# A change to a kernel

A Trainium2 kernel in raw Bass. Each change is traced through the code before it is run; then its result is given, and at the end why.

## The inputs

From the reference program:

~~~python
kernel_name = 'mk_flamingo_gated_d1_seqx_r4_6e78ff'
~~~

The reference program's inputs, by name, type and shape:

~~~text
x: float32 [16, 256, 512]
ctx_512: float32 [16, 256, 128]
g_xattn: float32 [1]
g_ffn: float32 [1]
L0_xattn_Wq: float32 [512, 512]
L0_xattn_Wkv_expand: float32 [1024, 128]
L0_xattn_Wout: float32 [512, 512]
L0_ffn_w_gate_up: float32 [2816, 512]
L0_ffn_w_down: float32 [512, 1408]
~~~

## The kernel

This version passes the check below. Parts that the changes do not touch are left out, as marked.

~~~python
from contextlib import ExitStack
import concourse.bass as bass
from concourse import mybir
F32 = mybir.dt.float32
F32R = mybir.dt.float32r
BF16 = mybir.dt.bfloat16
ALU = mybir.AluOpType
ACT = mybir.ActivationFunctionType
AX = mybir.AxisListType
P = 128
HD = 32
BLOCKS = 4
DMA = 16
ROUND = 12582912.0
QMAX = 127.0
QEPS = 1e-8
LNEPS = 1e-5
MASKED = -1e37
LOWEST = -3e38
def wait_for(eng, sem, count):
    if isinstance(count, int) and count <= 0:
        return
    eng.wait_ge(sem, count)
def stand_alone(eng, passed):
    eng.sem_inc(passed, 1)
def gated_block(nc, x, ctxT, g_xattn, g_ffn, WqT, WkvT, WoT, w1, w2, out):
    B, S, H = x.shape
    L = ctxT.shape[0]
    I = w2.shape[1]
    ST = S // P
    KH = H // P
    NHEAD = H // HD
    GROUPS = NHEAD // BLOCKS
    PAIRS = NHEAD // 2
    CAUSAL = S + P
    NT = B * ST
    W1T = 2 * I // P
    IT = I // P
    SCALE = float(HD) ** -0.5
    assert L == P and ST == 2 and KH == 4 and GROUPS == 4 and 2 * H <= 1024
    CHUNKS = [(0, 512), (512, 512), (1024, I - 1024)]
    HALVES = [(0, 6), (6, IT - 6)]
    MOVES = 3 * BLOCKS
    x1_scratch = nc.dram_tensor("x1_scratch", (NT, P, H), F32, kind="Internal").ap()
    xq_scratch = nc.dram_tensor("xq_scratch", (NT, P, H), BF16, kind="Internal").ap()
    w1_scratch = nc.dram_tensor("w1_scratch", (P, KH, 2 * I), BF16, kind="Internal").ap()
    w2_scratch = nc.dram_tensor("w2_scratch", (P, IT, H), BF16, kind="Internal").ap()
    with ExitStack() as top:
        def place(stack):
            return lambda name, shape, dt: stack.enter_context(nc.sbuf_tensor(name, shape, dt))
        def sem(name):
            return top.enter_context(nc.semaphore(name))
        keep = place(top)
        psum = top.enter_context(nc.psum_tensor("psum", [P, 8, 512], F32))
        def bank16(k):
            return psum[:, k, :].bitcast(BF16)
        passed = {n: sem(n + "_passed") for n in ("sp", "pool", "dve")}
# ... lines 58 to 75 left out
        lo_rows = inA("lo_rows", [P, 1], F32)
# ... lines 77 to 79 left out
        WB = 4
# ... lines 81 to 108 left out
        ROWS = [(n, H) for n in range(W1T)] + [(W1T + n, I) for n in range(KH)]
        PARTS = [[(0, KH)] if w == H else HALVES for _, w in ROWS]
        PART0 = [sum(len(p) for p in PARTS[:n]) for n in range(len(ROWS) + 1)]
        with nc.Block() as block:
# ... lines 113 to 172 left out
            def _(act):
                for k, (name, hi, raw) in enumerate((("wq", wq_hi, wraw), ("wkv", wkv_hi, wkvraw), ("wo", wo_hi, woraw))):
                    act.wait_ge(s_w[name], DMA)
                    act.activation(hi[:], raw[:], ACT.Copy).then_inc(s_hi, 1)
                act.wait_ge(s_w["g"], 2 * DMA)
                act.activation(gates[:], graw[:], ACT.Tanh).then_inc(s_gate, 1)
                for n, w in ROWS:
                    act.wait_ge(s_rinv, n + 1)
                    wait_for(act, s_rint, n + 1 - WB)
                    act.activation(wmag[:, n % WB, 0:w], wrow[:, n % WB, 0:w], ACT.Identity,
                                   scale=winv[:, n % WB:n % WB + 1], bias=round_bias[:, 0:1]).then_inc(s_rmag, 1)
            @block.vector
            def _(dve):
# ... lines 186 to 201 left out
                for n, w in ROWS:
# ... lines 203 to 209 left out
                    wait_for(dve, s_rmag, n + 1 - WB)
                    dve.reciprocal(winv[:, n % WB:n % WB + 1], w_scale[:, n:n + 1]).then_inc(s_rinv, 1)
                    if n >= WB - 1:
                        copy_out(n + 1 - WB)
# ... lines 214 to 216 left out
            def _(pe):
                pe.wait_ge(s_id16, 1)
                for n, w in ROWS:
                    pe.wait_ge(s_rint, n + 1)
                    for k, (j0, nj) in enumerate(PARTS[n]):
                        part = PART0[n] + k
                        wait_for(pe, s_rTc, part - 3)
                        for j in range(nj):
                            last = pe.transpose(bank16(part % 4)[:, j * P:(j + 1) * P],
                                                wint[:, n % WB, (j0 + j) * P:(j0 + j + 1) * P], ident16[:])
                        last.then_inc(s_rT, 1)
# ... lines 228 to 234 left out
        q_hi = inA("q_hi", [P, KH, S], F32R)
        q_lo = inA("q_lo", [P, KH, S], F32R)
        k_hi = inA("k_hi", [P, KH, S], F32R)
        k_lo = inA("k_lo", [P, KH, S], F32R)
        qs = inA("qs", [P, 2, NHEAD, S], F32R)
# ... lines 240 to 249 left out
        rec = inA("rec", [P, S], F32)
        rec_hi = inA("rec_hi", [P, S], F32R)
        rec2 = inA("rec2", [P, S], F32R)
# ... lines 253 to 256 left out
        xqT = inA("xqT", [P, ST, KH, P], BF16)
        st1 = inA("st1", [P, ST, 6], F32)
        mv1 = inA("mv1", [P, ST, 2], F32)
        ve1 = inA("ve1", [P, ST], F32)
        rs1 = inA("rs1", [P, ST], F32)
        nb1 = inA("nb1", [P, ST], F32)
        st2 = inA("st2", [P, ST, 6], F32)
        mv2 = inA("mv2", [P, ST, 2], F32)
        ve2 = inA("ve2", [P, ST], F32)
        rs2 = inA("rs2", [P, ST], F32)
        nb2 = inA("nb2", [P, ST], F32)
# ... lines 268 to 273 left out
            t_lo max_done nm_hi nm_lo on_done o_lo q_lo k_lo x1_done xt_copied rec_done rec_hi rec_split
            st1 mv1 st2 mv2 am2 sx2 sxk ri2
            c_hi c_split sel_done ve1 rs1 nb1 ve2 rs2 nb2 xm_done xq_done""".split()
        s = {n: sem("a_" + n) for n in names}
        def present(batch):
            return not isinstance(batch, int) or 0 <= batch < B
        WORK = [("K", 0, 1), ("K", 1, 1), ("BC", 0, -1), ("BC", 1, -1), ("Q", 0, 1), ("Q", 1, 1), ("O", 0, -1),
                ("O", 1, -1), ("V", 0, 1), ("V", 1, 1), ("T", 0, 2), ("T", 1, 2), ("XT", 0, -1), ("XT", 1, -1)]
        FREED = {"T": "t_lo", "BC": "on_done", "Q": "q_lo", "K": "k_lo", "O": "x1_done", "V": "v_copied",
                 "XT": "xt_copied"}
        def work_bank(pe, b, what, t):
            i = [w[:2] for w in WORK].index((what, t))
            at, slot = i, b
            while True:
                at -= 2
                if at < 0:
                    at, slot = at + len(WORK), slot - 1
                    if isinstance(slot, int) and slot < -3:
                        break
                w, k, d = WORK[at]
                if present(slot + d):
                    wait_for(pe, s[FREED[w]], 2 * (slot + d) + k + 1)
                    break
            return 6 + i % 2
        LOOP = (3, 13)
        def run_slots(eng, slot):
            for b in range(-3, LOOP[0]):
                slot(b, b % 2, b // 2)
            with eng.Fori(0, (LOOP[1] - LOOP[0]) // 2) as i:
                for d in range(2):
                    slot(2 * i + LOOP[0] + d, (LOOP[0] + d) % 2, i + (LOOP[0] + d) // 2)
            for b in range(LOOP[1], B + 1):
                slot(b, b % 2, b // 2)
        x_tok = x.rearrange("b (t p) h -> b p t h", p=P)
        c_bat = ctxT.rearrange("l (b s) -> b l s", s=S)
        x1_bat = x1_scratch.rearrange("(b t) p h -> b p t h", t=ST)
        xq_bat = xq_scratch.rearrange("(b t) p h -> b p t h", t=ST)
        with nc.Block() as block:
            @block.sync
            def _(sp):
                def spread_heads(hi, lo, dst, order, moved, sem_hi, sem_lo, batch, par):
                    for part in sorted(set(order)):
                        src, ready = ((hi, sem_hi), (lo, sem_lo))[part]
                        sp.wait_ge(ready, 2 * batch + 2)
                        for piece in [k for k in range(3) if order[k] == part]:
                            for j in range(BLOCKS):
                                sp.dma_start(dst[HD * piece:HD * (piece + 1), par, GROUPS * j:GROUPS * (j + 1), :].bitcast(F32),
                                             src[HD * j:HD * (j + 1), :, :].bitcast(F32)).then_inc(moved, DMA)
                def slot(b, par, turn):
                    nb, tb = b + 1, b - 1
                    if present(b + 3):
                        wait_for(sp, s["t_done"], 2 * (b + 2))
                        sp.dma_start(xln[:, 1 - par], x_tok[b + 3]).then_inc(s[f"x_loaded{1 - par}"], DMA)
                    if present(nb):
                        wait_for(sp, s["st_done"], PAIRS * (nb - 1))
                        stand_alone(sp, passed["sp"])
                        spread_heads(k_hi, k_lo, ks, (0, 1, 0), s["k_moved"], s["k_hi"], s["k_lo"], nb, 1 - par)
                        spread_heads(q_hi, q_lo, qs, (0, 0, 1), s["q_moved"], s["q_hi"], s["q_lo"], nb, 1 - par)
                    if present(tb):
                        sp.wait_ge(s["x1_done"], 2 * tb + 2)
                        sp.dma_start(x1_bat[tb], x1[:]).then_inc(s["x1_stored"], DMA)
                    if present(b):
                        wait_for(sp, s["x1_done"], 2 * b)
                        sp.dma_start(xres[:], x_tok[b]).then_inc(s["xres_loaded"], DMA)
                    if present(b + 3):
                        wait_for(sp, s["c_split"], b + 3)
                        stand_alone(sp, passed["sp"])
                        sp.dma_start(craw[:], c_bat[b + 3]).then_inc(s["c_loaded"], DMA)
                    if present(tb):
                        sp.wait_ge(s["xt_copied"], 2 * tb + 2)
                        stand_alone(sp, passed["sp"])
                        sp.dma_start(xq_bat[tb], xqT[:].rearrange("p t k c -> p t (k c)")).then_inc(s["xq_stored"], DMA)
                run_slots(sp, slot)
                sp.wait_ge(s["x1_stored"], DMA * B)
                sp.wait_ge(s["xq_stored"], DMA * B)
            @block.gpsimd
            def _(pool):
                def rsqrt(mv, ve, rs, nb, n, t, count):
                    pool.wait_ge(s["mv" + n], count)
                    stand_alone(pool, passed["pool"])
                    pool.tensor_scalar(ve[:, t:t + 1], mv[:, t, 1:2], 1.0, LNEPS, ALU.mult, ALU.add).then_inc(s["ve" + n], 1)
                    pool.wait_ge(s["ve" + n], count)
                    pool.tensor_tensor(rs[:, t:t + 1], ve[:, t:t + 1], neg_half[:], ALU.pow).then_inc(s["rs" + n], 1)
                    pool.wait_ge(s["rs" + n], count)
                    stand_alone(pool, passed["pool"])
                    pool.tensor_scalar(nb[:, t:t + 1], mv[:, t, 0:1], rs[:, t:t + 1], -1.0, ALU.mult, ALU.mult).then_inc(s["nb" + n], 1)
                def slot(b, par, turn):
                    tb = b - 1
                    def select(pair):
                        if present(b):
                            pool.wait_ge(s["exp_done"], PAIRS * b + pair + 1)
                            stand_alone(pool, passed["pool"])
                            blk = prob[:, (pair // 2) % 2, pair % 2, 0:2, :, :].rearrange("p k h q -> p (k h) q")
                            pool.affine_select(out=blk, in_=blk, compare_op=ALU.is_ge, fill=0.0, base=0,
                                               pattern=[[0, 4], [1, P]], channel_multiplier=-1).then_inc(s["sel_done"], 1)
                    def quantise(t):
                        if present(tb):
                            pool.wait_ge(s["ri2"], 2 * tb + t + 1)
                            stand_alone(pool, passed["pool"])
                            pool.tensor_scalar(xn2[:, t, :], xn2[:, t, :], ri2[:, t:t + 1], ROUND,
                                               ALU.mult, ALU.add).then_inc(s["xm_done"], 1)
                            pool.wait_ge(s["xm_done"], 2 * tb + t + 1)
                            wait_for(pool, s["xt_done"], 2 * tb)
                            stand_alone(pool, passed["pool"])
                            pool.tensor_scalar(xq[:, t, :], xn2[:, t, :], 1.0, -ROUND,
                                               ALU.mult, ALU.add).then_inc(s["xq_done"], 1)
                    if present(tb):
                        for k in range(2):
                            pool.wait_ge(s["o_hi"], 2 * tb + k + 1)
                            wait_for(pool, s["o_done"], 2 * tb)
                            pool.tensor_tensor(o_lo[:, 2 * k:2 * k + 2, :], u[:, 2 * k:2 * k + 2, :],
                                               o_hi[:, 2 * k:2 * k + 2, :].bitcast(F32), ALU.subtract).then_inc(s["o_lo"], 1)
                    if present(b + 2):
                        wait_for(pool, s["xh_done"], 2 * (b + 2))
                        for t in range(ST):
                            rsqrt(mv1, ve1, rs1, nb1, "1", t, 2 * (b + 2) + t + 1)
                    select(0)
                    select(1)
                    if present(tb):
                        wait_for(pool, s["xn2_done"], 2 * tb)
                        rsqrt(mv2, ve2, rs2, nb2, "2", 0, 2 * tb + 1)
                        rsqrt(mv2, ve2, rs2, nb2, "2", 1, 2 * tb + 2)
                    select(2)
                    select(3)
                    quantise(0)
                    select(4)
                    select(5)
                    if present(b + 2):
                        pool.wait_ge(s["c_loaded"], DMA * (b + 3))
                        wait_for(pool, s["v_done"], 2 * (b + 2))
                        stand_alone(pool, passed["pool"])
                        pool.tensor_scalar(c_hi[:], craw[:], 1.0, 0.0, ALU.mult, ALU.add).then_inc(s["c_hi"], 1)
                        pool.wait_ge(s["c_hi"], b + 3)
                        pool.tensor_tensor(c_lo[:], craw[:], c_hi[:].bitcast(F32), ALU.subtract).then_inc(s["c_split"], 1)
                    quantise(1)
                    select(6)
                    select(7)
                run_slots(pool, slot)
            @block.scalar
            def _(act):
                def slot(b, par, turn):
                    nb, tb = b + 1, b - 1
                    def high(name, hi, m):
                        if present(nb):
                            act.wait_ge(s[name + "_done"], 2 * nb + m + 1)
                            wait_for(act, s[name + "_moved"], DMA * MOVES * nb)
                            act.activation(hi[:, 2 * m:2 * m + 2, :],
                                           psum[:, 6 + m, :].rearrange("p (g c) -> p g c", c=S), ACT.Copy).then_inc(s[name + "_hi"], 1)
                    high("k", k_hi, 0)
                    high("k", k_hi, 1)
                    if present(tb):
                        for k in range(2):
                            act.wait_ge(s["on_done"], 2 * tb + k + 1)
                            wait_for(act, s["o_done"], 2 * tb)
                            act.activation(o_hi[:, 2 * k:2 * k + 2, :], u[:, 2 * k:2 * k + 2, :], ACT.Copy).then_inc(s["o_hi"], 1)
                    high("q", q_hi, 0)
                    high("q", q_hi, 1)
                    if present(b):
                        act.wait_ge(s["mt_done"], b + 1)
                        wait_for(act, s["m_moved"], 2 * DMA * b)
                        act.activation(nmT[:], psum[0:2 * NHEAD, 0, 0:S], ACT.Copy).then_inc(s["mt_copied"], 1)
                        act.wait_ge(s["mt_copied"], b + 1)
                        wait_for(act, s["st_done"], PAIRS * (b - 1))
                        for part in range(2):
                            act.dma_start(qs[3 * HD + part:3 * HD + part + 1, par, :, :].bitcast(F32),
                                          nmT[NHEAD * part:NHEAD * (part + 1), :].bitcast(F32)).then_inc(s["m_moved"], DMA)
                    def values(t):
                        if present(nb):
                            act.wait_ge(s["v_done"], 2 * nb + t + 1)
                            wait_for(act, s["pv_done"], GROUPS * (nb - 1))
                            act.activation(v[:, 1 - par, t, :], psum[:, 6 + t, :], ACT.Copy).then_inc(s["v_copied"], 1)
                    def norm1(t):
                        if present(b + 2):
                            act.wait_ge(s["nb1"], 2 * (b + 2) + t + 1)
                            act.activation(xln[:, par, t, :], xln[:, par, t, :], ACT.Identity, scale=rs1[:, t:t + 1],
                                           bias=nb1[:, t:t + 1]).then_inc(s["xh_done"], 1)
                    def high_t(t):
                        if present(b + 2):
                            act.wait_ge(s["t_done"], 2 * (b + 2) + t + 1)
                            wait_for(act, s["q_done"], 2 * (b + 2))
                            act.activation(xT_hi[:, :, t * P:(t + 1) * P],
                                           psum[:, 6 + t, :].rearrange("p (k c) -> p k c", c=P), ACT.Copy).then_inc(s["t_hi"], 1)
                    def norm2(t):
                        if present(tb):
                            act.wait_ge(s["nb2"], 2 * tb + t + 1)
                            wait_for(act, s["xq_done"], 2 * tb)
                            act.activation(xn2[:, t, :], x1[:, t, :], ACT.Identity, scale=rs2[:, t:t + 1],
                                           bias=nb2[:, t:t + 1]).then_inc(s["xn2_done"], 1)
                    def exps(pair):
                        if present(b):
                            g = pair // 2
                            act.wait_ge(s["st_done"], PAIRS * b + pair + 1)
                            wait_for(act, s["pv_done"], GROUPS * b + g - 1)
                            bank = 2 * (pair % 2)
                            act.activation(prob[:, g % 2, pair % 2].rearrange("p k h q -> p h k q"),
                                           psum[:, bank:bank + 2, 0:CAUSAL].rearrange("p h (k q) -> p h k q", q=P), ACT.Exp,
                                           scale=SCALE).then_inc(s["exp_done"], 1)
                    def copy_u(g):
                        if present(b):
                            act.wait_ge(s["pv_done"], GROUPS * b + g + 1)
                            wait_for(act, s["o_lo"], 2 * b)
                            act.activation(u[:, g, :], psum[:, 4, 0:S], ACT.Copy).then_inc(s["u_copied"], 1)
                    norm1(0)
                    norm1(1)
                    exps(0)
                    exps(1)
                    values(0)
                    values(1)
                    norm2(0)
                    exps(2)
                    high_t(0)
                    exps(3)
                    norm2(1)
                    copy_u(0)
                    exps(4)
                    high_t(1)
                    exps(5)
                    copy_u(1)
                    exps(6)
                    exps(7)
                    copy_u(2)
                    copy_u(3)
                run_slots(act, slot)
            @block.vector
            def _(dve):
                dve.memset(ks[3 * HD:3 * HD + 2, :, :, :].bitcast(F32), 1.0).then_inc(s["ones_set"], 1)
                def slot(b, par, turn):
                    nb, tb = b + 1, b - 1
                    def maxima(first):
                        if present(b):
                            for h in range(first, first + 4):
                                for t in range(ST):
                                    n = 2 * h + t
                                    if t == 0:
                                        dve.wait_ge(s["s_done"], NHEAD * b + h + 1)
                                    wait_for(dve, s["max_done"], 2 * NHEAD * b + n - 3)
                                    stand_alone(dve, passed["dve"])
                                    cols = slice(0, P) if t == 0 else slice(P, CAUSAL)
                                    m = mask[:, P:S] if t == 0 else mask[:]
                                    w = P if t == 0 else S
                                    dve.tensor_tensor_reduce(junk[:, n % 4, 0:w], psum[:, h % 4, cols], m, 1.0, LOWEST,
                                                             ALU.add, ALU.max, mx[:, par, t, h:h + 1]).then_inc(s["max_done"], 1)
                    def split(name, batch, lo, hi, bank, m):
                        if present(batch):
                            dve.wait_ge(s[name + "_hi"], 2 * batch + m + 1)
                            dve.tensor_tensor(lo, bank, hi.bitcast(F32), ALU.subtract).then_inc(s[name + "_lo"], 1)
                    def split_qk(name, lo, hi, m):
                        if present(nb):
                            wait_for(dve, s[name + "_moved"], DMA * MOVES * nb)
                            split(name, nb, lo[:, 2 * m:2 * m + 2, :], hi[:, 2 * m:2 * m + 2, :],
                                  psum[:, 6 + m, :].rearrange("p (g c) -> p g c", c=S), m)
                    def split_t(t):
                        if present(b + 2):
                            wait_for(dve, s["q_done"], 2 * (b + 2))
                            split("t", b + 2, xT_lo[:, :, t * P:(t + 1) * P], xT_hi[:, :, t * P:(t + 1) * P],
                                  psum[:, 6 + t, :].rearrange("p (k c) -> p k c", c=P), t)
                    def normalise(k):
                        if present(tb):
                            dve.wait_ge(s["bc_done"], 2 * tb + k + 1)
                            dve.wait_ge(s["u_copied"], GROUPS * tb + 2 * k + 2)
                            uu = u[:, 2 * k:2 * k + 2, :].rearrange("p g c -> p (g c)")
                            dve.tensor_tensor(uu, psum[:, 6 + k, :], uu, ALU.mult).then_inc(s["on_done"], 1)
                    maxima(0)
                    split_qk("k", k_lo, k_hi, 0)
                    maxima(4)
                    split_qk("k", k_lo, k_hi, 1)
                    normalise(0)
                    normalise(1)
                    maxima(8)
                    split_qk("q", q_lo, q_hi, 0)
                    maxima(12)
                    if present(b):
                        dve.wait_ge(s["max_done"], 2 * NHEAD * (b + 1))
                        wait_for(dve, s["mt_done"], b)
                        dve.tensor_scalar(nm[:, :, 0, :], mx[:, par, :, :], -1.0, None, ALU.mult).then_inc(s["nm_hi"], 1)
                        dve.wait_ge(s["nm_hi"], b + 1)
                        dve.scalar_tensor_tensor(out=nm[:, :, 1, :], in0=mx[:, par, :, :], scalar=-1.0,
                                                 in1=nm[:, :, 0, :].bitcast(F32), op0=ALU.mult,
                                                 op1=ALU.subtract).then_inc(s["nm_lo"], 1)
                    split_qk("q", q_lo, q_hi, 1)
                    if present(b + 2):
                        dve.wait_ge(s[f"x_loaded{par}"], DMA * (turn + 2))
                        for t in range(ST):
                            dve.bn_stats(st1[:, t, :], xln[:, par, t, :]).then_inc(s["st1"], 1)
                            dve.wait_ge(s["st1"], 2 * (b + 2) + t + 1)
                            wait_for(dve, s["nb1"], 2 * (b + 2))
                            stand_alone(dve, passed["dve"])
                            dve.bn_aggr(mv1[:, t, :], st1[:, t, :]).then_inc(s["mv1"], 1)
                    def residual(t):
                        if present(tb):
                            bank = 6 + t
                            dve.wait_ge(s["o_done"], 2 * tb + t + 1)
                            dve.wait_ge(s["xres_loaded"], DMA * (tb + 1))
                            wait_for(dve, s["x1_stored"], DMA * tb)
                            wait_for(dve, s["xn2_done"], 2 * tb)
                            dve.scalar_tensor_tensor(out=x1[:, t, :], in0=psum[:, bank, :], scalar=gates[:, 0:1],
                                                     in1=xres[:, t, :], op0=ALU.mult, op1=ALU.add).then_inc(s["x1_done"], 1)
                            dve.wait_ge(s["x1_done"], 2 * tb + t + 1)
                            dve.bn_stats(st2[:, t, :], x1[:, t, :]).then_inc(s["st2"], 1)
                            dve.wait_ge(s["st2"], 2 * tb + t + 1)
                            wait_for(dve, s["nb2"], 2 * tb)
                            stand_alone(dve, passed["dve"])
                            dve.bn_aggr(mv2[:, t, :], st2[:, t, :]).then_inc(s["mv2"], 1)
                    def step(t):
                        if present(tb):
                            n = 2 * tb + t + 1
                            dve.wait_ge(s["xn2_done"], n)
                            dve.tensor_reduce(am2[:, t:t + 1], xn2[:, t, :], AX.X, ALU.max,
                                              apply_absolute_value=True).then_inc(s["am2"], 1)
                            dve.wait_ge(s["am2"], n)
                            wait_for(dve, s["xm_done"], 2 * tb)
                            dve.tensor_scalar(sx2[:, t:t + 1], am2[:, t:t + 1], 1.0 / QMAX, QEPS,
                                              ALU.mult, ALU.max).then_inc(s["sx2"], 1)
                            dve.wait_ge(s["sx2"], n)
                            dve.reciprocal(ri2[:, t:t + 1], sx2[:, t:t + 1]).then_inc(s["ri2"], 1)
                            tile = 2 * tb + t
                            at = x_scale[:, tile, :] if isinstance(tile, int) else x_scale[:, bass.ds(tile, 1), :]
                            dve.tensor_copy(at[..., 0:1], sx2[:, t:t + 1]).then_inc(s["sxk"], 1)
                            dve.tensor_scalar(at[..., 1:2], sx2[:, t:t + 1], 1.0 / QMAX, None, ALU.mult).then_inc(s["sxk"], 1)
                    residual(0)
                    residual(1)
                    step(0)
                    split_t(0)
                    step(1)
                    split_t(1)
                    if present(tb):
                        for t in range(ST):
                            dve.wait_ge(s["xt_done"], 2 * tb + t + 1)
                            wait_for(dve, s["xq_stored"], DMA * tb)
                            dve.tensor_copy(xqT[:, t, :, :].rearrange("p k c -> p (k c)"), bank16(6 + t)[:, 0:H]).then_inc(s["xt_copied"], 1)
                    if present(b):
                        dve.wait_ge(s["pv_done"], GROUPS * (b + 1))
                        wait_for(dve, s["rec_split"], b)
                        dve.reciprocal(rec[:], psum[:, 5, 0:S]).then_inc(s["rec_done"], 1)
                        dve.wait_ge(s["rec_done"], b + 1)
                        dve.tensor_copy(rec_hi[:], rec[:]).then_inc(s["rec_hi"], 1)
                        dve.wait_ge(s["rec_hi"], b + 1)
                        wait_for(dve, s["bc_done"], 2 * b)
                        dve.scalar_tensor_tensor(out=rec2[:], in0=rec_hi[:].bitcast(F32), scalar=lo_rows[:, 0:1],
                                                 in1=rec[:], op0=ALU.mult, op1=ALU.add).then_inc(s["rec_split"], 1)
                run_slots(dve, slot)
            @block.tensor
            def _(pe):
                def product(acc, terms, first=True):
                    for n, (lhsT, rhs) in enumerate(terms):
                        last = pe.matmul(acc, lhsT, rhs, start=(n == 0), stop=(n == len(terms) - 1))
                    return last
                pe.wait_ge(s["ones_set"], 1)
                def slot(b, par, turn):
                    nb, tb = b + 1, b - 1
                    def transposed(t):
                        if present(b + 2):
                            pe.wait_ge(s["xh_done"], 2 * (b + 2) + t + 1)
                            bank = work_bank(pe, b, "T", t)
                            for k in range(KH):
# ... lines 629 to 631 left out
                    def scores(first):
                        if present(b):
                            if first == 0:
                                pe.wait_ge(s["q_moved"], DMA * MOVES * (b + 1))
                                pe.wait_ge(s["k_moved"], DMA * MOVES * (b + 1))
                            for h in range(first, first + 4):
                                if h >= 4:
                                    pe.wait_ge(s["max_done"], 2 * (NHEAD * b + h - 3))
                                else:
                                    wait_for(pe, s["exp_done"], PAIRS * b - (1 if h < 2 else 0))
                                K = 3 * HD
                                pe.matmul(psum[:, h % 4, 0:P], qs[0:K, par, h, 0:P], ks[0:K, par, h, 0:P],
                                          start=True, stop=True)
                                pe.matmul(psum[:, h % 4, P:CAUSAL], qs[0:K, par, h, P:S], ks[0:K, par, h, 0:S],
                                          start=True, stop=True).then_inc(s["s_done"], 1)
                    def broadcast(k):
                        if present(tb):
                            pe.wait_ge(s["rec_split"], tb + 1)
                            bank = work_bank(pe, b, "BC", k)
                            for g in (2 * k, 2 * k + 1):
                                last = pe.matmul(psum[:, bank, (g % 2) * S:(g % 2 + 1) * S], spread[:, g, :], rec2[:],
                                                 start=True, stop=True)
                            last.then_inc(s["bc_done"], 1)
                    def project(name, m):
                        if present(nb):
                            bank = work_bank(pe, b, name, m)
                            if name == "Q":
                                pe.wait_ge(s["t_lo"], 2 * nb + 2)
                            else:
                                pe.wait_ge(s["c_split"], nb + 1)
                            for g in (2 * m, 2 * m + 1):
                                o = slice(g * P, (g + 1) * P)
                                acc = psum[:, bank, (g % 2) * S:(g % 2 + 1) * S]
                                if name == "Q":
                                    terms = [(w[:, k, o], xx[:, k, :]) for k in range(KH)
                                             for w, xx in ((wq_hi, xT_hi), (wq_lo, xT_hi), (wq_hi, xT_lo))]
                                else:
                                    terms = [(w[:, o], cc[:]) for w, cc in ((wkv_hi, c_hi), (wkv_lo, c_hi), (wkv_hi, c_lo))]
                                last = product(acc, terms)
                            last.then_inc(s[name.lower() + "_done"], 1)
                    def values(t):
                        if present(nb):
                            bank = work_bank(pe, b, "V", t)
                            o = slice(t * P, (t + 1) * P)
                            product(psum[:, bank, :], [(cc[:, o], w[:, H:2 * H]) for cc, w in
                                                       ((c_hi, wkv_hi), (c_lo, wkv_hi), (c_hi, wkv_lo))]).then_inc(s["v_done"], 1)
                    def output(t):
                        if present(tb):
                            pe.wait_ge(s["o_lo"], 2 * tb + 2)
                            bank = work_bank(pe, b, "O", t)
                            o = slice(t * P, (t + 1) * P)
                            product(psum[:, bank, :], [(oo[:, g, o], w[:, g, :]) for g in range(GROUPS) for oo, w in
                                                       ((o_hi, wo_hi), (o_lo, wo_hi), (o_hi, wo_lo))]).then_inc(s["o_done"], 1)
                    def score_pair(pair):
                        if not present(b):
                            return
                        g, j = pair // 2, 2 * (pair % 2)
                        if pair >= 2:
                            pe.wait_ge(s["exp_done"], PAIRS * b + pair - 1)
                        K = 3 * HD + 2
                        for d in range(2):
                            h, bank = GROUPS * (j + d) + g, 2 * (pair % 2) + d
                            early = psum[:, bank, 0:CAUSAL].rearrange("p (k q) -> p k q", q=P)[:, 0:3:2, :]
                            pe.matmul(early, ks[0:K, par, h, 0:P], qs[0:K, par, h, 0:S].rearrange("p (k q) -> p k q", q=P),
                                      start=True, stop=True)
                            last = pe.matmul(psum[:, bank, P:S], ks[0:K, par, h, P:S], qs[0:K, par, h, P:S],
                                             start=True, stop=True)
                        last.then_inc(s["st_done"], 1)
                    def weigh(g):
                        if not present(b):
                            return
                        pe.wait_ge(s["sel_done"], PAIRS * b + 2 * g + 2)
                        if g == 0:
                            pe.wait_ge(s["v_copied"], 2 * b + 2)
                            wait_for(pe, s["rec_done"], b)
                        wait_for(pe, s["u_copied"], GROUPS * b + g)
                        for bank, k in ((4, 0), (4, 1), (5, 0), (5, 1)):
                            for j in range(BLOCKS):
                                rows = slice(HD * j, HD * (j + 1))
                                head = slice(g * P + HD * j, g * P + HD * (j + 1))
                                lhsT = v[:, par, k, head] if bank == 4 else one_in_4[:, g, :]
                                rhs = prob[:, g % 2, j // 2, 0:3:2, j % 2, :] if k == 0 else prob[:, g % 2, j // 2, 1, j % 2, :]
                                start = k == 0 and (bank == 4 or g == 0)
                                acc = psum[rows, bank, k * P:S]
                                if k == 0:
                                    acc = acc.rearrange("p (k q) -> p k q", q=P)
                                last = pe.matmul(acc, lhsT, rhs, start=start, stop=(k == 1),
                                                 tile_position=(0, HD * j), skip_group_check=True)
                        last.then_inc(s["pv_done"], 1)
                    def transposed_q(t):
                        if present(tb):
                            pe.wait_ge(s["xq_done"], 2 * tb + t + 1)
                            bank = work_bank(pe, b, "XT", t)
                            for k in range(KH):
                                last = pe.transpose(bank16(bank)[:, k * P:(k + 1) * P], xq[:, t, k * P:(k + 1) * P], ident16[:])
                            last.then_inc(s["xt_done"], 1)
                    scores(0)
                    project("K", 0)
                    scores(4)
                    project("K", 1)
                    broadcast(0)
                    broadcast(1)
                    scores(8)
                    project("Q", 0)
                    scores(12)
                    project("Q", 1)
                    if present(b):
                        pe.wait_ge(s["nm_lo"], b + 1)
                        for t in range(ST):
                            last = pe.transpose(psum[0:2 * NHEAD, 0, t * P:(t + 1) * P],
                                                nm[:, t, :, :].rearrange("p a h -> p (a h)").bitcast(F32), ident[:])
                        last.then_inc(s["mt_done"], 1)
                    output(0)
                    output(1)
                    if present(b):
                        pe.wait_ge(s["m_moved"], 2 * DMA * (b + 1))
                    score_pair(0)
                    score_pair(1)
                    values(0)
                    values(1)
                    score_pair(2)
                    transposed(0)
                    score_pair(3)
                    weigh(0)
                    score_pair(4)
                    transposed(1)
                    score_pair(5)
                    weigh(1)
                    score_pair(6)
                    score_pair(7)
                    weigh(2)
                    transposed_q(0)
                    transposed_q(1)
                    weigh(3)
                run_slots(pe, slot)
        stage_a.close()
        inB = place(top)
        w1q = inB("w1q", [P, KH, 2 * I], BF16)
        w2q = inB("w2q", [P, IT, H], BF16)
# ... lines 771 to 788 left out
        def is_tile(t):
            return not isinstance(t, int) or 0 <= t < NT
        FLOOP = (8, NT - 4)
# ... lines 792 to 801 left out
        NW = W1T + KH
        NSTEPS = -(-NW // 4) + (1 if W1T % 4 else 0)
        with nc.Block() as block:
            @block.sync
            def _(sp):
                sp.dma_start(w1q[:], w1_scratch).then_inc(f["w1_loaded"], DMA)
                sp.dma_start(w2q[:], w2_scratch).then_inc(f["w2_loaded"], DMA)
                def load_x(t, r):
                    sp.dma_start(xqb[:, r].rearrange("p k c -> p (k c)"), xq_scratch[t]).then_inc(f[f"x_loaded{r}"], DMA)
                for t in range(2):
                    load_x(t, t)
                def slot(t, r, turn, lap):
                    if is_tile(t + 2):
                        wait_for(sp, f["gu_done"], 6 * (t - 1))
                        stand_alone(sp, passed["sp"])
                        load_x(t + 2, (r + 2) % 4)
                    if is_tile(t - 3):
                        wait_for(sp, f["out_done"], t - 4)
                        stand_alone(sp, passed["sp"])
                        sp.dma_start(x1b[:, (r - 3) % 2], x1_scratch[t - 3]).then_inc(f[f"x1_loaded{(r - 3) % 2}"], DMA)
                    if is_tile(t - 4):
                        sp.wait_ge(f["out_done"], t - 3)
                        sp.dma_start(out_tiles[t - 4], y[:, r % 2]).then_inc(f[f"stored{r % 2}"], DMA)
                run_tiles(sp, slot)
                for p in range(2):
                    sp.wait_ge(f[f"stored{p}"], DMA * NT // 2)
# ... lines 828 to 983 left out
def kernel(x, ctx_512, g_xattn, g_ffn, L0_xattn_Wq, L0_xattn_Wkv_expand, L0_xattn_Wout, L0_ffn_w_gate_up,
# ... lines 985 to 1002 left out
    args = [nc.dram_tensor(n, a.shape, mybir.dt.from_np(a.dtype), kind="ExternalInput").ap()
            for n, a in arrays.items()]
    out = nc.dram_tensor("out_dram", x.shape, F32, kind="ExternalOutput").ap()
# ... lines 1006 to 1009 left out
~~~

## The check

Each version is built for the chip and then run in the instruction-level simulator with its race detector on. The run must end, and the outputs must be finite and agree with the reference within bounds. A version can fail by a data race, a semaphore race, a deadlock, NaN or inf, wrong values, a read of memory that it has not written, or a refusal by the build. The simulator fills memory that was never written with NaN and refuses most reads of bytes that still belong to an earlier tile.

## Change 1, to the kernel above

~~~diff
--- before.py
+++ after.py
@@ -277,8 +277,8 @@
         s = {n: sem("a_" + n) for n in names}
         def present(batch):
             return not isinstance(batch, int) or 0 <= batch < B
-        WORK = [("K", 0, 1), ("K", 1, 1), ("BC", 0, -1), ("BC", 1, -1), ("Q", 0, 1), ("Q", 1, 1), ("O", 0, -1),
-                ("O", 1, -1), ("V", 0, 1), ("V", 1, 1), ("T", 0, 2), ("T", 1, 2), ("XT", 0, -1), ("XT", 1, -1)]
+        WORK = [("K", 0, 1), ("K", 1, 1), ("BC", 0, -1), ("BC", 1, -1), ("XT", 0, -2), ("XT", 1, -2), ("V", 0, 1),
+                ("V", 1, 1), ("O", 0, -1), ("O", 1, -1), ("Q", 0, 1), ("Q", 1, 1), ("T", 0, 2), ("T", 1, 2)]
         FREED = {"T": "t_lo", "BC": "on_done", "Q": "q_lo", "K": "k_lo", "O": "x1_done", "V": "v_copied",
                  "XT": "xt_copied"}
         def work_bank(pe, b, what, t):
@@ -302,7 +302,7 @@
             with eng.Fori(0, (LOOP[1] - LOOP[0]) // 2) as i:
                 for d in range(2):
                     slot(2 * i + LOOP[0] + d, (LOOP[0] + d) % 2, i + (LOOP[0] + d) // 2)
-            for b in range(LOOP[1], B + 1):
+            for b in range(LOOP[1], B + 2):
                 slot(b, b % 2, b // 2)
         x_tok = x.rearrange("b (t p) h -> b p t h", p=P)
         c_bat = ctxT.rearrange("l (b s) -> b l s", s=S)
@@ -328,21 +328,22 @@
                         wait_for(sp, s["st_done"], PAIRS * (nb - 1))
                         stand_alone(sp, passed["sp"])
                         spread_heads(k_hi, k_lo, ks, (0, 1, 0), s["k_moved"], s["k_hi"], s["k_lo"], nb, 1 - par)
-                        spread_heads(q_hi, q_lo, qs, (0, 0, 1), s["q_moved"], s["q_hi"], s["q_lo"], nb, 1 - par)
+                    if present(b - 2):
+                        sp.wait_ge(s["xt_copied"], 2 * (b - 2) + 2)
+                        stand_alone(sp, passed["sp"])
+                        sp.dma_start(xq_bat[b - 2], xqT[:].rearrange("p t k c -> p t (k c)")).then_inc(s["xq_stored"], DMA)
                     if present(tb):
                         sp.wait_ge(s["x1_done"], 2 * tb + 2)
                         sp.dma_start(x1_bat[tb], x1[:]).then_inc(s["x1_stored"], DMA)
                     if present(b):
                         wait_for(sp, s["x1_done"], 2 * b)
                         sp.dma_start(xres[:], x_tok[b]).then_inc(s["xres_loaded"], DMA)
+                    if present(nb):
+                        spread_heads(q_hi, q_lo, qs, (0, 0, 1), s["q_moved"], s["q_hi"], s["q_lo"], nb, 1 - par)
                     if present(b + 3):
                         wait_for(sp, s["c_split"], b + 3)
                         stand_alone(sp, passed["sp"])
                         sp.dma_start(craw[:], c_bat[b + 3]).then_inc(s["c_loaded"], DMA)
-                    if present(tb):
-                        sp.wait_ge(s["xt_copied"], 2 * tb + 2)
-                        stand_alone(sp, passed["sp"])
-                        sp.dma_start(xq_bat[tb], xqT[:].rearrange("p t k c -> p t (k c)")).then_inc(s["xq_stored"], DMA)
                 run_slots(sp, slot)
                 sp.wait_ge(s["x1_stored"], DMA * B)
                 sp.wait_ge(s["xq_stored"], DMA * B)
@@ -384,30 +385,28 @@
                             pool.tensor_tensor(o_lo[:, 2 * k:2 * k + 2, :], u[:, 2 * k:2 * k + 2, :],
                                                o_hi[:, 2 * k:2 * k + 2, :].bitcast(F32), ALU.subtract).then_inc(s["o_lo"], 1)
                     if present(b + 2):
-                        wait_for(pool, s["xh_done"], 2 * (b + 2))
-                        for t in range(ST):
-                            rsqrt(mv1, ve1, rs1, nb1, "1", t, 2 * (b + 2) + t + 1)
-                    select(0)
-                    select(1)
-                    if present(tb):
-                        wait_for(pool, s["xn2_done"], 2 * tb)
-                        rsqrt(mv2, ve2, rs2, nb2, "2", 0, 2 * tb + 1)
-                        rsqrt(mv2, ve2, rs2, nb2, "2", 1, 2 * tb + 2)
-                    select(2)
-                    select(3)
-                    quantise(0)
-                    select(4)
-                    select(5)
-                    if present(b + 2):
                         pool.wait_ge(s["c_loaded"], DMA * (b + 3))
                         wait_for(pool, s["v_done"], 2 * (b + 2))
                         stand_alone(pool, passed["pool"])
                         pool.tensor_scalar(c_hi[:], craw[:], 1.0, 0.0, ALU.mult, ALU.add).then_inc(s["c_hi"], 1)
                         pool.wait_ge(s["c_hi"], b + 3)
                         pool.tensor_tensor(c_lo[:], craw[:], c_hi[:].bitcast(F32), ALU.subtract).then_inc(s["c_split"], 1)
+                        wait_for(pool, s["xh_done"], 2 * (b + 2))
+                        for t in range(ST):
+                            rsqrt(mv1, ve1, rs1, nb1, "1", t, 2 * (b + 2) + t + 1)
+                    if present(tb):
+                        wait_for(pool, s["xn2_done"], 2 * tb)
+                        rsqrt(mv2, ve2, rs2, nb2, "2", 0, 2 * tb + 1)
+                    select(0)
+                    select(1)
+                    if present(tb):
+                        rsqrt(mv2, ve2, rs2, nb2, "2", 1, 2 * tb + 2)
+                    select(2)
+                    select(3)
+                    quantise(0)
+                    for pair in range(4, PAIRS):
+                        select(pair)
                     quantise(1)
-                    select(6)
-                    select(7)
                 run_slots(pool, slot)
             @block.scalar
             def _(act):
@@ -426,8 +425,17 @@
                             act.wait_ge(s["on_done"], 2 * tb + k + 1)
                             wait_for(act, s["o_done"], 2 * tb)
                             act.activation(o_hi[:, 2 * k:2 * k + 2, :], u[:, 2 * k:2 * k + 2, :], ACT.Copy).then_inc(s["o_hi"], 1)
-                    high("q", q_hi, 0)
-                    high("q", q_hi, 1)
+                    if present(b - 2):
+                        for t in range(ST):
+                            act.wait_ge(s["xt_done"], 2 * (b - 2) + t + 1)
+                            wait_for(act, s["xq_stored"], DMA * (b - 2))
+                            act.activation(xqT[:, t, :, :].rearrange("p k c -> p (k c)"), bank16(6 + t)[:, 0:H],
+                                           ACT.Copy).then_inc(s["xt_copied"], 1)
+                    if present(nb):
+                        for t in range(ST):
+                            act.wait_ge(s["v_done"], 2 * nb + t + 1)
+                            wait_for(act, s["pv_done"], GROUPS * (nb - 1))
+                            act.activation(v[:, 1 - par, t, :], psum[:, 6 + t, :], ACT.Copy).then_inc(s["v_copied"], 1)
                     if present(b):
                         act.wait_ge(s["mt_done"], b + 1)
                         wait_for(act, s["m_moved"], 2 * DMA * b)
@@ -437,11 +445,6 @@
                         for part in range(2):
                             act.dma_start(qs[3 * HD + part:3 * HD + part + 1, par, :, :].bitcast(F32),
                                           nmT[NHEAD * part:NHEAD * (part + 1), :].bitcast(F32)).then_inc(s["m_moved"], DMA)
-                    def values(t):
-                        if present(nb):
-                            act.wait_ge(s["v_done"], 2 * nb + t + 1)
-                            wait_for(act, s["pv_done"], GROUPS * (nb - 1))
-                            act.activation(v[:, 1 - par, t, :], psum[:, 6 + t, :], ACT.Copy).then_inc(s["v_copied"], 1)
                     def norm1(t):
                         if present(b + 2):
                             act.wait_ge(s["nb1"], 2 * (b + 2) + t + 1)
@@ -474,20 +477,20 @@
                             wait_for(act, s["o_lo"], 2 * b)
                             act.activation(u[:, g, :], psum[:, 4, 0:S], ACT.Copy).then_inc(s["u_copied"], 1)
                     norm1(0)
+                    high("q", q_hi, 0)
                     norm1(1)
                     exps(0)
                     exps(1)
-                    values(0)
-                    values(1)
-                    norm2(0)
+                    high("q", q_hi, 1)
                     exps(2)
                     high_t(0)
                     exps(3)
-                    norm2(1)
+                    norm2(0)
                     copy_u(0)
                     exps(4)
                     high_t(1)
                     exps(5)
+                    norm2(1)
                     copy_u(1)
                     exps(6)
                     exps(7)
@@ -534,13 +537,24 @@
                             uu = u[:, 2 * k:2 * k + 2, :].rearrange("p g c -> p (g c)")
                             dve.tensor_tensor(uu, psum[:, 6 + k, :], uu, ALU.mult).then_inc(s["on_done"], 1)
                     maxima(0)
+                    if present(tb):
+                        dve.wait_ge(s["pv_done"], GROUPS * b)
+                        wait_for(dve, s["rec_split"], tb)
+                        dve.reciprocal(rec[:], psum[:, 5, 0:S]).then_inc(s["rec_done"], 1)
                     split_qk("k", k_lo, k_hi, 0)
+                    if present(tb):
+                        dve.wait_ge(s["rec_done"], b)
+                        dve.tensor_copy(rec_hi[:], rec[:]).then_inc(s["rec_hi"], 1)
                     maxima(4)
+                    if present(tb):
+                        dve.wait_ge(s["rec_hi"], b)
+                        wait_for(dve, s["bc_done"], 2 * tb)
+                        dve.scalar_tensor_tensor(out=rec2[:], in0=rec_hi[:].bitcast(F32), scalar=lo_rows[:, 0:1],
+                                                 in1=rec[:], op0=ALU.mult, op1=ALU.add).then_inc(s["rec_split"], 1)
                     split_qk("k", k_lo, k_hi, 1)
+                    maxima(8)
                     normalise(0)
                     normalise(1)
-                    maxima(8)
-                    split_qk("q", q_lo, q_hi, 0)
                     maxima(12)
                     if present(b):
                         dve.wait_ge(s["max_done"], 2 * NHEAD * (b + 1))
@@ -550,7 +564,6 @@
                         dve.scalar_tensor_tensor(out=nm[:, :, 1, :], in0=mx[:, par, :, :], scalar=-1.0,
                                                  in1=nm[:, :, 0, :].bitcast(F32), op0=ALU.mult,
                                                  op1=ALU.subtract).then_inc(s["nm_lo"], 1)
-                    split_qk("q", q_lo, q_hi, 1)
                     if present(b + 2):
                         dve.wait_ge(s[f"x_loaded{par}"], DMA * (turn + 2))
                         for t in range(ST):
@@ -591,26 +604,13 @@
                             dve.tensor_copy(at[..., 0:1], sx2[:, t:t + 1]).then_inc(s["sxk"], 1)
                             dve.tensor_scalar(at[..., 1:2], sx2[:, t:t + 1], 1.0 / QMAX, None, ALU.mult).then_inc(s["sxk"], 1)
                     residual(0)
+                    split_qk("q", q_lo, q_hi, 0)
                     residual(1)
+                    split_qk("q", q_lo, q_hi, 1)
+                    split_t(0)
                     step(0)
-                    split_t(0)
+                    split_t(1)
                     step(1)
-                    split_t(1)
-                    if present(tb):
-                        for t in range(ST):
-                            dve.wait_ge(s["xt_done"], 2 * tb + t + 1)
-                            wait_for(dve, s["xq_stored"], DMA * tb)
-                            dve.tensor_copy(xqT[:, t, :, :].rearrange("p k c -> p (k c)"), bank16(6 + t)[:, 0:H]).then_inc(s["xt_copied"], 1)
-                    if present(b):
-                        dve.wait_ge(s["pv_done"], GROUPS * (b + 1))
-                        wait_for(dve, s["rec_split"], b)
-                        dve.reciprocal(rec[:], psum[:, 5, 0:S]).then_inc(s["rec_done"], 1)
-                        dve.wait_ge(s["rec_done"], b + 1)
-                        dve.tensor_copy(rec_hi[:], rec[:]).then_inc(s["rec_hi"], 1)
-                        dve.wait_ge(s["rec_hi"], b + 1)
-                        wait_for(dve, s["bc_done"], 2 * b)
-                        dve.scalar_tensor_tensor(out=rec2[:], in0=rec_hi[:].bitcast(F32), scalar=lo_rows[:, 0:1],
-                                                 in1=rec[:], op0=ALU.mult, op1=ALU.add).then_inc(s["rec_split"], 1)
                 run_slots(dve, slot)
             @block.tensor
             def _(pe):
@@ -719,8 +719,8 @@
                                                  tile_position=(0, HD * j), skip_group_check=True)
                         last.then_inc(s["pv_done"], 1)
                     def transposed_q(t):
-                        if present(tb):
-                            pe.wait_ge(s["xq_done"], 2 * tb + t + 1)
+                        if present(b - 2):
+                            pe.wait_ge(s["xq_done"], 2 * (b - 2) + t + 1)
                             bank = work_bank(pe, b, "XT", t)
                             for k in range(KH):
                                 last = pe.transpose(bank16(bank)[:, k * P:(k + 1) * P], xq[:, t, k * P:(k + 1) * P], ident16[:])
@@ -731,24 +731,26 @@
                     project("K", 1)
                     broadcast(0)
                     broadcast(1)
+                    transposed_q(0)
+                    transposed_q(1)
                     scores(8)
-                    project("Q", 0)
+                    values(0)
+                    values(1)
                     scores(12)
-                    project("Q", 1)
+                    output(0)
                     if present(b):
                         pe.wait_ge(s["nm_lo"], b + 1)
                         for t in range(ST):
                             last = pe.transpose(psum[0:2 * NHEAD, 0, t * P:(t + 1) * P],
                                                 nm[:, t, :, :].rearrange("p a h -> p (a h)").bitcast(F32), ident[:])
                         last.then_inc(s["mt_done"], 1)
-                    output(0)
                     output(1)
+                    project("Q", 0)
                     if present(b):
                         pe.wait_ge(s["m_moved"], 2 * DMA * (b + 1))
                     score_pair(0)
                     score_pair(1)
-                    values(0)
-                    values(1)
+                    project("Q", 1)
                     score_pair(2)
                     transposed(0)
                     score_pair(3)
@@ -760,8 +762,6 @@
                     score_pair(6)
                     score_pair(7)
                     weigh(2)
-                    transposed_q(0)
-                    transposed_q(1)
                     weigh(3)
                 run_slots(pe, slot)
         stage_a.close()
~~~

### Trace

**Step 1. The diff, hunk by hunk.**
- `WORK`: new order K, BC, XT (batch b-2), V, O, Q, T; decides the waits on PSUM banks 6 and 7.
- `run_slots`: one more slot, b = B+1.
- Sync: q spreads move behind the x1 store and xres load; the xqT store is for b-2 and moves earlier.
- Pool: c_hi/c_lo and the first rsqrt group move ahead; rsqrt 2 and the selects are reordered.
- Scalar: xqT copies (b-2) move here from Vector; v copies move before nmT; `high("q")` and `norm2` move later.
- Vector: rec/rec_hi/rec2 move to the next slot, for tb; both `normalise` calls move behind `maxima(8)`; q splits move among the residuals; splits and steps swap; the xqT copies leave.
- Tensor: `transposed_q` is for b-2 and sits before `scores(8)`; values before `scores(12)`; output and Q projections move.

**Step 2. Does the table agree with the Tensor issue order?**
The Tensor calls that use banks 6 and 7 now run K0 K1 BC0 BC1 XT0 XT1 V0 V1 O0 O1 Q0 Q1 T0 T1. `WORK` has the same fourteen entries in that order, with T at batch b+2 and XT at b-2. The index parity equals t throughout, so `return 6 + i % 2` still matches the readers' `psum[:, 6 + t, :]`. The bank numbers agree.

**Step 3. The extra slot.**
At b = B+1, `present(tb)` tests B and fails, while `present(b - 2)` tests B-1 and holds. XT0 walks back past BC0 and K0, then in slot B past T0 and Q0 (absent), and lands on O0 with batch B-1: a wait for `x1_done` of 2(B-1)+1. The residual of slot B gives that. The final `xq_stored` wait for DMA*B has B stores, one for each b from 2 to B+1. The count fits.

**Step 4. The moved reciprocal.**
For tb the Vector engine waits `pv_done` at GROUPS*b, all four groups of batch b-1, before reading bank 5. `weigh(0)` of slot b has `wait_for(pe, s["rec_done"], b)`, so it cannot overwrite bank 5 before the read ends. In slot 1, `rec_done` goes to 1 and the Tensor wait is for 1. `rec` is protected from the earlier batch by `rec_split` at tb, which also covers the reader of `rec_hi`, and `rec2` by `bc_done` at 2*tb. The broadcast waits `rec_split` at tb+1 = b; its increment follows `maxima(4)`, whose scores the Tensor engine issues before `broadcast(0)`. No cycle forms there.

**Step 5. The new Scalar copy of xqT.**
It reads PSUM through the bf16 view and writes SBUF in bf16. The PSUM page of the Trainium skill lets ScalarE read PSUM at any element-aligned address, and its restriction on narrow types concerns writes into PSUM, so the operands are legal. The `xt_done` wait orders the read behind the transposes, and `xq_stored` at DMA*(b-2) protects the previous store's source. For V0, `work_bank` finds XT0 and waits `xt_copied`, which closes the bank reuse.

**Step 6. What does XT0 wait for?**
`transposed_q(0)` calls `work_bank(pe, b, "XT", 0)`. The index is 4, and `at -= 2` gives 2, the entry `("BC", 0, -1)`. `FREED["BC"]` is `on_done`, so the wait is for 2*(b-1)+1. The only increment of `on_done` is in `normalise(k)`, one per call, two per slot with `present(tb)`. Where does `normalise(0)` now stand against the Tensor stream?

Tensor order: `scores(4)`, K1, `broadcast(0)`, `broadcast(1)`, `transposed_q(0)`, `transposed_q(1)`, `scores(8)`.
Vector order: `maxima(4)`, rec2, k split 1, `maxima(8)`, `normalise(0)`.
`maxima(8)` begins with `dve.wait_ge(s["s_done"], NHEAD * b + h + 1)` at h = 8. The slots where all three batches are present decide this.

**Step 7. Slots up to 1.**
For b = -3 to 0 there is no `normalise`, and XT is absent. In slot 1 XT tests batch -1 and is skipped, so the Tensor engine reaches `scores(8)` after the broadcasts. Heads 8 to 11 need `max_done` at 2*(16+5) = 42 up to 48, all supplied by `maxima(4)`. `maxima(8)` therefore ends, and `normalise(0)` and `normalise(1)` follow when `bc_done` and `u_copied` arrive. `on_done` becomes 2. V0 skips the absent XT and waits `on_done` at 1, behind `scores(8)`, so slot 1 proceeds there.

**Step 8. Slot 2, with numbers.**
NHEAD is GROUPS*BLOCKS = 16. The Tensor engine issues heads 0 to 7, bringing `s_done` to 32+8 = 40, then K1 and both broadcasts. For XT0 batch 0 is present; `xq_done` is asked for 1, which slot 1's quantise supplies. Next, `work_bank` evaluates slot + d = 2-1 = 1 and issues a wait for `on_done` >= 2*1+0+1 = 3. The value is 2.

The Vector engine finishes `maxima(4)`, rec2 and the k split, then stands at `s_done` >= 32+8+1 = 41. The value is 40, and the 41st increment belongs to head 8, behind XT0 in the Tensor stream. The third `on_done` increment is behind `maxima(8)` in the Vector stream. Can another engine supply either? `s_done` is raised only in `scores`, and `on_done` only in `normalise`. No such path exists, so the two engines wait on each other for ever.

**Step 9. Could the skip inside `wait_for` open it?**
It returns only for an integer count of 0 or less; here the count is 3. `present(1)` and `present(2)` hold, since B is 16. Slot 2 is in the unrolled prologue `range(-3, LOOP[0])`, so no symbolic value is involved.

**Step 10. The remaining places, for something met earlier.**
Pool's c_hi write waits `v_done` at 2(b+2), meaning values of batch b+1 in the same slot. Those matmuls follow K in the Tensor order and do not wait on Pool's later selects. Sync's q spread stands behind `x1_done` of tb; `residual(1)` needs only the q split whose `q_moved` count belongs to the earlier batch. The `xq` overwrite waits `xt_done` at 2*tb. In slots -3 to 1 these waits find their increments, and no unordered access turned up. The omitted lines of `transposed` concern T only and do not touch the cycle.

**Step 11. Weighing.**
The cycle of step 8 holds on every schedule and needs only printed lines: the XT wait for `on_done` >= 3 before `scores(8)`, and `normalise(0)` behind `maxima(8)`. No earlier fault was found. The forecast is a deadlock in slot 2.

Verdict before the run: it deadlocks (chance of passing: 2 in 100).

### Result

The version deadlocked.

~~~text
DeadlockException: Deadlock detected!
simulate(): machine quiescent with 13 timeline(s) still parked — deadlock:
  Core 0: DVE waits for PE, PE waits for DVE.
  The program has branches, so an instruction said to be still to come may never run.
  Core 0: DVE is stuck at I-3290 (EventSemaphore, just before kernel.py:517): a_s_done (Sem142) is 40 and must be >= 41. PE I-5452 (Matmult, kernel.py:645) would add 1, but comes 10 instructions after I-5440, where PE is stuck; 87 more instructions would add to it.
  Core 0: PE is stuck at I-5440 (Matmult, kernel.py:726): a_on_done (Sem163) is 2 and must be >= 3. DVE I-3318 (TensorTensor, kernel.py:538) would add 1, but comes 25 instructions after I-3290, where DVE is stuck; 13 more instructions would add to it.
  Core 0: PL is stuck at I-1449 (EventSemaphore, just before kernel.py:385): a_o_hi (Sem150) is 2 and must be >= 3. ACT I-2205 (Activation, kernel.py:427) would add 1, but comes 1 instruction after I-2204, where ACT is stuck; 13 more instructions would add to it.
  Core 0: SP is stuck at I-995 (EventSemaphore, just before kernel.py:334): a_xt_copied (Sem168) is 0 and must be >= 2. ACT I-2210 (Activation, kernel.py:432) would add 1, but comes 4 inst
~~~

## Trying a fix

Step 8 found it: `PE` stands in `transposed_q(0)` with `a_on_done` 2 of 3, `DVE` before `maxima(8)` with `a_s_done` 40 of 41. The moved `normalise` calls close the cycle; they must precede `maxima(8)`, which also keeps the new XT order.

~~~diff
--- before.py
+++ after.py
@@ -553,7 +553,7 @@
                                                  in1=rec[:], op0=ALU.mult, op1=ALU.add).then_inc(s["rec_split"], 1)
                     split_qk("k", k_lo, k_hi, 1)
-                    maxima(8)
                     normalise(0)
                     normalise(1)
+                    maxima(8)
                     maxima(12)
                     if present(b):
~~~

`normalise` now needs only both broadcasts, which precede XT0 in the Tensor stream, and `u_copied` from the previous slot. The broadcasts need `rec_split` and `k_lo`, both raised earlier on Vector. So `on_done` reaches 3 and `scores(8)` follows. The remaining risk lies beyond slot 2, where the moved Q, V and xqT work first runs together; the printed waits there, up to slot B+1, appear to be supplied in order. Chance of passing: 88 in 100.

The patched version passed the check.

The run confirms that the cycle is gone and nothing behind it fails the check; the patched version was not run on a chip. The patch cures the fault, giving up the move of `normalise` behind `maxima(8)`. "they must precede `maxima(8)`" is too strong: by the code, issuing both `transposed_q` calls behind `scores(8)` would also break it. "beyond slot 2" is false: slot 2 after XT0 was untried too, and the moved Q, V and xqT work first runs together there.

## Why change 1 failed

The deciding rule comes from the code: two engines' streams may not each hold a wait ahead of the increment that the other's wait needs. One such wait alone is harmless here: in the patched version the XT0 wait still stands ahead of `scores(8)`. Before the change, both `normalise` calls stood ahead of `maxima(8)`, and the first Tensor wait on their count stood behind `scores(8)`, in `project("Q", 0)`. The Trainium skill's page on debugging hangs lists unsatisfiable semaphore waits as a cause of hangs, so a chip would hang too.

The trace in hindsight. The forecast was right, and steps 6, 8 and 9 decided it and hold. Step 1 has a false detail: of the two pieces of Pool's stream that it says move ahead, only the `c_hi`/`c_lo` work does. The first `rsqrt` group was already before `select(0)` and now stands behind that work. In step 10, "needs only" is false: `residual(1)` also waits for `o_done`, `xres_loaded`, `x1_stored` and `xn2_done`, and the q split in front of it waits for the new batch's `q_hi`. The verdict rests on neither detail. The result settles that slots up to 1 let PE and DVE through. The accesses judged in steps 3 to 5 belong to slots from 1 on; the patched version keeps those lines, which supports them in the simulator only.

To carry over. When a PSUM bank user is moved ahead of other matmuls, or the work that frees the bank is moved behind a reader of those matmuls on another engine, follow both streams in the first slot where the moved user and the bank's previous user are both present, and check that the two waits do not each stand ahead of the increment that the other needs.
